# Fill schedule reordered, vector-engine low-part splits deferred by one step, and semaphore counts rebased every second batch

A Trainium2 kernel in raw Bass, reviewed for correctness before it was run.

## The reference

~~~python
import numpy as np
import jax
import jax.numpy as jnp
def _softmax(x, axis=-1):
    return jax.nn.softmax(x, axis=axis)
def _gelu(x):
    return jax.nn.gelu(x, approximate=True)
def _silu(x):
    return jax.nn.silu(x)
def _sigmoid(x):
    return jax.nn.sigmoid(x)
def _layernorm(x, axis=-1, eps=1e-05):
    m = jnp.mean(x, axis=axis, keepdims=True)
    v = jnp.var(x, axis=axis, keepdims=True)
    return (x - m) / jnp.sqrt(v + eps)
def _scatter_add(tgt, idx, src, axis=0):
    return tgt.at[idx].add(src)
def _segment_sum(src, seg, n):
    return jax.ops.segment_sum(src, seg, n)
kernel_name = 'mk_flamingo_gated_d1_seqx_r4_d8269b'
def setup_inputs(seed: int=0):
    np.random.seed(seed)
    _w = jnp.asarray
    def _rec_inputs():
        import jax
        import jax.numpy as jnp
        _rk = jax.random.key(seed)
        x = -0.000929 + 1 * jax.random.normal(jax.random.fold_in(_rk, 1), (16, 256, 256), jnp.float32)
        _lenS = 256 - jax.random.randint(jax.random.fold_in(_rk, 7), (16,), 0, max(1, 256 // 4) + 1, jnp.int32)
        _lenS2 = 77 - jax.random.randint(jax.random.fold_in(_rk, 8), (16,), 0, max(1, 77 // 4) + 1, jnp.int32)
        _ctx_1024P = jax.random.normal(jax.random.fold_in(_rk, 11), (16, 16, 256), jnp.float32)
        _ctx_1024c = jax.random.dirichlet(jax.random.fold_in(_rk, 511), 0.3 * jnp.ones((16,), jnp.float32), (16, 77))
        _ctx_1024t = jnp.einsum('bsk,bkd->bsd', _ctx_1024c, _ctx_1024P)
        _ctx_1024t = _ctx_1024t * jax.lax.rsqrt(jnp.mean(jnp.square(_ctx_1024t)) + 1e-12) * 0.953939
        ctx_1024 = -5.72187e-05 + 0.999849 * (_ctx_1024t + 0.3 * jax.random.normal(jax.random.fold_in(_rk, 611), (16, 77, 256), jnp.float32))
        _g = jax.random.normal(jax.random.fold_in(_rk, 9001), (2, 1), jnp.float32)
        _g = jnp.sign(_g) * jnp.maximum(jnp.abs(_g), 1.0) + (_g == 0) * 1.0
        g_xattn = _g[0]
        g_ffn = _g[1]
        return (x, ctx_1024, g_xattn, g_ffn)
    x, ctx_1024, g_xattn, g_ffn = _rec_inputs()
    def _L0_xattn_setup():
        import jax, jax.numpy as jnp
        import numpy as np
        DIM = 256
        DIM_HEAD = 64
        HEADS = 8
        INNER = DIM_HEAD * HEADS
        EPS = 1e-05
        def _layernorm(x, w, b):
            mu = jnp.mean(x, axis=-1, keepdims=True)
            var = jnp.var(x, axis=-1, keepdims=True)
            return (x - mu) * jax.lax.rsqrt(var + EPS) * w + b
        key = jax.random.key(seed)
        ks = jax.random.split(key, 7)
        b, n_lat, n_med = (16, 64, 1024)
        latents = jax.random.normal(ks[0], (b, n_lat, DIM), dtype=jnp.float32)
        x = jax.random.normal(ks[1], (b, n_med, DIM), dtype=jnp.float32)
        s = 1.0 / np.sqrt(DIM)
        Wq = jax.random.normal(ks[2], (DIM, INNER), dtype=jnp.float32) * s
        Wkv = jax.random.normal(ks[3], (DIM, 2 * INNER), dtype=jnp.float32) * s
        Wo = jax.random.normal(ks[4], (INNER, DIM), dtype=jnp.float32) * (1.0 / np.sqrt(INNER))
        ln_media_w = jnp.ones((DIM,), jnp.float32)
        ln_media_b = jnp.zeros((DIM,), jnp.float32)
        ln_lat_w = jnp.ones((DIM,), jnp.float32)
        ln_lat_b = jnp.zeros((DIM,), jnp.float32)
        return {'latents': latents, 'x': x, 'ln_lat_w': ln_lat_w, 'ln_lat_b': ln_lat_b, 'ln_media_w': ln_media_w, 'ln_media_b': ln_media_b, 'Wq': Wq, 'Wkv': Wkv, 'Wo': Wo}
    _L0_xattn_all = _L0_xattn_setup()
    _L0_xattn_in = {k: v for k, v in _L0_xattn_all.items() if k in ('ln_lat_w', 'ln_lat_b', 'ln_media_w', 'ln_media_b', 'Wq', 'Wkv', 'Wo')}
    del _L0_xattn_all
    def _L0_ffn_setup():
        import jax, jax.numpy as jnp
        import numpy as np
        BITS = 8
        LORA_RANK = 16
        LORA_ALPHA = 32
        SCALING = LORA_ALPHA / LORA_RANK
        def fake_quant_weight(w, bits=BITS):
            qmax = 2.0 ** (bits - 1) - 1
            scale = jnp.max(jnp.abs(w)) / qmax
            wq = jnp.clip(jnp.round(w / scale), -qmax - 1, qmax) * scale
            return w + jax.lax.stop_gradient(wq - w)
        def qat_lora_linear(x, W, b, A, B):
            Wq = fake_quant_weight(W)
            base = jnp.einsum('bsi,oi->bso', x, Wq) + b
            lora = jnp.einsum('bsr,or->bso', jnp.einsum('bsi,ri->bsr', x, A), B)
            return base + SCALING * lora
        key = jax.random.key(seed)
        ks = jax.random.split(key, 9)
        d, f = (256, 1024)
        s_in = 1.0 / np.sqrt(d)
        s_ff = 1.0 / np.sqrt(f)
        return {'hidden_states': jax.random.normal(ks[0], (4, 512, d), jnp.float32), 'W_fc': jax.random.normal(ks[1], (f, d), jnp.float32) * s_in, 'b_fc': jnp.zeros((f,), jnp.float32), 'A_fc': jax.random.normal(ks[2], (LORA_RANK, d), jnp.float32) * s_in, 'B_fc': jnp.zeros((f, LORA_RANK), jnp.float32), 'W_proj': jax.random.normal(ks[3], (d, f), jnp.float32) * s_ff, 'b_proj': jnp.zeros((d,), jnp.float32), 'A_proj': jax.random.normal(ks[4], (LORA_RANK, f), jnp.float32) * s_ff, 'B_proj': jnp.zeros((d, LORA_RANK), jnp.float32)}
    _L0_ffn_all = _L0_ffn_setup()
    _L0_ffn_in = {k: v for k, v in _L0_ffn_all.items() if k in ('W_fc', 'b_fc', 'A_fc', 'B_fc', 'W_proj', 'b_proj', 'A_proj', 'B_proj')}
    del _L0_ffn_all
    return {'x': x, 'ctx_1024': ctx_1024, 'g_xattn': g_xattn, 'g_ffn': g_ffn, 'L0_xattn_ln_lat_w': _L0_xattn_in['ln_lat_w'], 'L0_xattn_ln_lat_b': _L0_xattn_in['ln_lat_b'], 'L0_xattn_ln_media_w': _L0_xattn_in['ln_media_w'], 'L0_xattn_ln_media_b': _L0_xattn_in['ln_media_b'], 'L0_xattn_Wq': _L0_xattn_in['Wq'], 'L0_xattn_Wkv': _L0_xattn_in['Wkv'], 'L0_xattn_Wo': _L0_xattn_in['Wo'], 'L0_ffn_W_fc': _L0_ffn_in['W_fc'], 'L0_ffn_b_fc': _L0_ffn_in['b_fc'], 'L0_ffn_A_fc': _L0_ffn_in['A_fc'], 'L0_ffn_B_fc': _L0_ffn_in['B_fc'], 'L0_ffn_W_proj': _L0_ffn_in['W_proj'], 'L0_ffn_b_proj': _L0_ffn_in['b_proj'], 'L0_ffn_A_proj': _L0_ffn_in['A_proj'], 'L0_ffn_B_proj': _L0_ffn_in['B_proj']}
def reference(x, ctx_1024, g_xattn, g_ffn, L0_xattn_ln_lat_w, L0_xattn_ln_lat_b, L0_xattn_ln_media_w, L0_xattn_ln_media_b, L0_xattn_Wq, L0_xattn_Wkv, L0_xattn_Wo, L0_ffn_W_fc, L0_ffn_b_fc, L0_ffn_A_fc, L0_ffn_B_fc, L0_ffn_W_proj, L0_ffn_b_proj, L0_ffn_A_proj, L0_ffn_B_proj):
    import jax
    import jax.numpy as jnp
    def _L0_xattn_ref(latents, x, ln_lat_w, ln_lat_b, ln_media_w, ln_media_b, Wq, Wkv, Wo):
        import jax, jax.numpy as jnp
        import numpy as np
        DIM = 256
        DIM_HEAD = 64
        HEADS = 8
        INNER = DIM_HEAD * HEADS
        EPS = 1e-05
        def _layernorm(x, w, b):
            mu = jnp.mean(x, axis=-1, keepdims=True)
            var = jnp.var(x, axis=-1, keepdims=True)
            return (x - mu) * jax.lax.rsqrt(var + EPS) * w + b
        lat = _layernorm(latents, ln_lat_w, ln_lat_b)
        med = _layernorm(x, ln_media_w, ln_media_b)
        q = lat @ Wq
        lat_kv = lat @ Wkv
        med_kv = med @ Wkv
        lk, lv = jnp.split(lat_kv, 2, axis=-1)
        mk, mv = jnp.split(med_kv, 2, axis=-1)
        k = jnp.concatenate([lk, mk], axis=1)
        v = jnp.concatenate([lv, mv], axis=1)
        b_, ni, _ = q.shape
        nj = k.shape[1]
        qh = q.reshape(b_, ni, HEADS, DIM_HEAD).transpose(0, 2, 1, 3)
        kh = k.reshape(b_, nj, HEADS, DIM_HEAD).transpose(0, 2, 1, 3)
        vh = v.reshape(b_, nj, HEADS, DIM_HEAD).transpose(0, 2, 1, 3)
        scale = DIM_HEAD ** 0.5
        sim = jnp.einsum('bhid,bhjd->bhij', qh, kh) * scale
        attn = jax.nn.softmax(sim, axis=-1)
        out = jnp.einsum('bhij,bhjd->bhid', attn, vh)
        out = out.transpose(0, 2, 1, 3).reshape(b_, ni, INNER)
        return out @ Wo
    def _L0_ffn_ref(hidden_states, W_fc, b_fc, A_fc, B_fc, W_proj, b_proj, A_proj, B_proj):
        import jax, jax.numpy as jnp
        import numpy as np
        BITS = 8
        LORA_RANK = 16
        LORA_ALPHA = 32
        SCALING = LORA_ALPHA / LORA_RANK
        def fake_quant_weight(w, bits=BITS):
            qmax = 2.0 ** (bits - 1) - 1
            scale = jnp.max(jnp.abs(w)) / qmax
            wq = jnp.clip(jnp.round(w / scale), -qmax - 1, qmax) * scale
            return w + jax.lax.stop_gradient(wq - w)
        def qat_lora_linear(x, W, b, A, B):
            Wq = fake_quant_weight(W)
            base = jnp.einsum('bsi,oi->bso', x, Wq) + b
            lora = jnp.einsum('bsr,or->bso', jnp.einsum('bsi,ri->bsr', x, A), B)
            return base + SCALING * lora
        h = qat_lora_linear(hidden_states, W_fc, b_fc, A_fc, B_fc)
        h = jax.nn.gelu(h, approximate=False)
        h = qat_lora_linear(h, W_proj, b_proj, A_proj, B_proj)
        return h
    x = x + jnp.tanh(g_xattn[0]) * _L0_xattn_ref(_layernorm(x, axis=-1), ctx_1024, L0_xattn_ln_lat_w, L0_xattn_ln_lat_b, L0_xattn_ln_media_w, L0_xattn_ln_media_b, L0_xattn_Wq, L0_xattn_Wkv, L0_xattn_Wo)
    x = x + jnp.tanh(g_ffn[0]) * _L0_ffn_ref(_layernorm(x, axis=-1), L0_ffn_W_fc, L0_ffn_b_fc, L0_ffn_A_fc, L0_ffn_B_fc, L0_ffn_W_proj, L0_ffn_b_proj, L0_ffn_A_proj, L0_ffn_B_proj)
    return x
_drawn_inputs = setup_inputs
def setup_inputs(seed=0):
    import zlib
    import numpy as np
    out = dict(_drawn_inputs(seed))
    spreads = {'L0_xattn_ln_lat_w': (1.0, 0.2),
     'L0_xattn_ln_lat_b': (0.0, 0.1),
     'L0_xattn_ln_media_w': (1.0, 0.2),
     'L0_xattn_ln_media_b': (0.0, 0.1),
     'L0_ffn_b_fc': (0.0, 0.1),
     'L0_ffn_B_fc': (0.0, 0.1),
     'L0_ffn_b_proj': (0.0, 0.1),
     'L0_ffn_B_proj': (0.0, 0.1)}
    factors = {}
    for name, (base, spread) in spreads.items():
        noise = np.random.default_rng([zlib.crc32(name.encode()), seed]).standard_normal(out[name].shape)
        drawn = base * np.exp(spread * noise) if base else spread * noise
        out[name] = jnp.asarray(drawn.astype(out[name].dtype))
    for name, factor in factors.items():
        out[name] = (out[name] * factor).astype(out[name].dtype)
    return out
~~~

## The kernel before

This version passed the check below.

Parts that the change does not touch are left out, as marked.

~~~python
import concourse.bass as bass
from concourse import mybir
from contextlib import ExitStack
F32 = mybir.dt.float32
F32R = mybir.dt.float32r
ALU = mybir.AluOpType
ACT = mybir.ActivationFunctionType
AX = mybir.AxisListType
B, N, D = 16, 256, 256
M = 77
H, DH = 8, 64
INNER = H * DH
F = 1024
RANK = 16
P = 128
DT = D // P
RT = N // P
IT = INNER // P
FT = F // P
KEYS = N + M
KP = KEYS + 1
KT = 3
KROWS = [P, P, M]
SCALE = float(DH) ** 0.5
LORA_SCALE = 2.0
EPS = 1e-5
QMAX = 127.0
ROUND = 1.5 * 2.0 ** 23
STEPS = RT * H
BANKS = 3
FILL = [
    [("PJ", -2, 0, 0)],
    [("PJ", -2, 0, 1), ("PJ", -2, 0, 2)],
    [("PJ", -2, 0, 3)],
    [("V", 0, 2), ("WO", -1, 0)],
    [("WO", -1, 1)],
    [("PJ", -2, 1, 0), ("PJ", -2, 1, 1), ("LN", 1)],
    [("PJ", -2, 1, 2), ("YT", -1)],
    [("PJ", -2, 1, 3), ("XT", 1)],
    [("XS", 1), ("FC", -1)],
    [("K", 1, 0), ("K", 1, 1)],
    [("K", 1, 2)],
    [("Q", 1, 0)],
    [("K", 1, 3)],
    [("Q", 1, 1)],
    [("V", 1, 0)],
    [("V", 1, 1)],
]
PJ_PARTS = 4
FIRST_FILL = [("LN", 1), ("SP", 1, 0), ("XT", 1), ("XS", 1), ("K", 1, 0), ("SP", 1, 1), ("K", 1, 1), ("K", 1, 2),
              ("K", 1, 3), ("SP", 1, 2), ("Q", 1, 0), ("Q", 1, 1), ("V", 1, 0), ("V", 1, 1), ("SP", 1, 3)]
FFN_WEIGHTS = [
# ... lines 53 to 69 left out
BANKS_USED = {"XT": DT, "FC": FT // 2, "WO": 1, "YT": 1, "Q": 1, "K": 1, "V": 1, "LT": 1, "FW": 1}
def with_banks(steps):
    turn, held, result = 0, None, []
    for items in steps:
        result.append([])
        for name, rel, *args in items:
            if name == "PJ":
                if args[1] == 0:
                    held = turn % BANKS
                    turn += 1
                k = held
            else:
                k = turn % BANKS
                turn += BANKS_USED.get(name, 0)
            result[-1].append((name, rel, args, k))
    return result
class Tokens:
    def __init__(self, engine):
        self.engine = engine
        self.taken = {}
    def due(self, sem, n=1):
        count = self.taken.get(sem.name, (sem, 0))[1] + n
        self.taken[sem.name] = (sem, count)
        return count
    def rebase(self):
        for sem, count in self.taken.values():
            self.engine.sem_inc(sem, -count)
        self.taken = {}
def run_iterations(engine, iteration):
    iteration(-1)
    iteration(0)
    iteration(1)
    with engine.Fori(0, (B - 4) // 2) as pair:
        iteration(2 + 2 * pair, steady=True, parity=0)
        iteration(3 + 2 * pair, steady=True, parity=1)
    for b in range(B - 2, B + 2):
        iteration(b)
def plan(b, steady):
    if not steady and b == -1:
        return with_banks([FIRST_FILL])
    steps = FILL
    if not steady and b == 0:
        steps = [fill + extra for fill, extra in zip(FILL, FFN_WEIGHTS)]
    return [[i for i in fill if steady or 0 <= b + i[1] < B] for fill in with_banks(steps)]
def units(b, steady, s):
    def live(u):
        return steady or 0 <= (b if u >= 0 else b - 1) < B
    if not steady and b == -1:
        return False, False, None, False
    return live(s), live(s - 1), (s - 4) % STEPS // 2 if s % 2 == 0 and live(s - 4) else None, live(s - 3)
def gated_layer_kernel(nc, x, ctx_in, g_x, g_f, lat_w, lat_b, med_w, med_b, wq, wkv, wo,
                       w_fc, b_fc, a_fc, bb_fc, w_pj, b_pj, a_pj, bb_pj, out):
    stack = ExitStack()
    with stack:
        def sb(name, shape, dt=F32):
            return stack.enter_context(nc.sbuf_tensor(name, shape, dt))
        def sem(name):
            return stack.enter_context(nc.semaphore(name))
        def next_place():
            return -(-nc.sbuf_base // 32) * 32
        def overlay(name, shape, place):
            return nc.alloc_sbuf_tensor_at(name, shape, F32, offset=place)
        wq_hl = [sb(f"wq_{p}", [P, DT, INNER], F32R) for p in ("hi", "lo")]
        wkv_hl = [sb(f"wkv_{p}", [P, DT, 2 * INNER], F32R) for p in ("hi", "lo")]
# ... lines 134 to 163 left out
        neg_max = sb("neg_max", [P, 4])
        sums = sb("sums", [P, STEPS])
        inv_sums = sb("inv_sums", [P, STEPS])
        probs = [sb(f"probs{r}", [P, KEYS]) for r in range(2)]
        pt_hl = [[sb(f"pt{r}_{p}", [P, KT, N], F32R) for p in ("hi", "lo")] for r in range(2)]
# ... lines 169 to 183 left out
        def flat(t):
            return t[:, :, :].rearrange("p a n -> p (a n)")
        rows_flat = rows[:, :, :, :].rearrange("p a t d -> p (a t d)")
        wkv_in = rows_flat[:, 0:DT * 2 * INNER].rearrange("p (t n) -> p t n", t=DT)
# ... lines 188 to 196 left out
        k_cols, v_cols = slice(0, INNER), slice(INNER, 2 * INNER)
        all_cols = slice(0, None)
        splits = [(wkv_hl, wkv_in, k_cols, None), (wq_hl, wq_in, all_cols, SCALE),
                  (wkv_hl, wkv_in, v_cols, None), (wo_hl, wo_in, all_cols, gates[:, 0:1])]
        s_ps = [stack.enter_context(nc.psum_tensor(f"s_ps{r}", [P, 512], F32)) for r in range(2)]
        pt_ps = [stack.enter_context(nc.psum_tensor(f"pt_ps{r}", [P, 512], F32)) for r in range(2)]
        o_ps = stack.enter_context(nc.psum_tensor("o_ps", [P, 512], F32))
        g_ps = [stack.enter_context(nc.psum_tensor(f"g_ps{r}", [P, 512], F32)) for r in range(BANKS)]
# ... lines 205 to 226 left out
        pt_ready = sem("pt_ready")
        pt_hi_ready = sem("pt_hi_ready")
        pt_split = sem("pt_split")
        o_full = sem("o_full")
        o_hi_ready = sem("o_hi_ready")
        o_split = sem("o_split")
        x1_ready = sem("x1_ready")
        y_ready = sem("y_ready")
# ... lines 235 to 241 left out
        def evacuation(name, parity, args, k):
            bank = g_ps[k]
            if name == "YT":
                return yt_hl[0][:, :, :], yt_hl[1][:, :, :], bank[:, :].rearrange("p (c q) -> p c q", c=DT)
            if name == "Q":
                two = slice(2 * args[0], 2 * args[0] + 2)
                hi, lo = q_hl[parity]
                return hi[:, two, :], lo[:, two, :], bank[:, :].rearrange("p (t n) -> p t n", t=2)
            if name == "K":
                hi, lo = k_hl[parity]
                return hi[:, args[0], :], lo[:, args[0], :], bank[:, 0:KP]
            if name == "FW":
                hl, part, _ = ffn_banks[args[0]]
                source = bank[:, :]
                if hl is w2_hl:
                    source = source.rearrange("p (t d) -> p t d", t=2)
                return part(hl[0]), part(hl[1]), source
            rows = KROWS[args[0]]
            hi, lo = v_hl[parity]
            return hi[0:rows, args[0], :], lo[0:rows, args[0], :], bank[0:rows, :]
        def transposed(u):
            head, t = divmod(u, RT)
            hi, lo = pt_hl[head % 2]
            cols = slice(t * P, (t + 1) * P)
            return hi[:, :, cols], lo[:, :, cols], pt_ps[u % 2][:, 0:KT * P].rearrange("p (c q) -> p c q", c=KT)
        def head_output(head):
            part = slice(DH * (head % 2), DH * (head % 2) + DH)
            hi, lo = ot_hl
            return (hi[part, head // 2, :], lo[part, head // 2, :],
                    o_ps[part, 0:N])
        lora_groups = ((0, 512), (512, F), (F, F + D))
# ... lines 273 to 276 left out
        for f in range(FT // 2):
            ffn_banks.append((w2_hl, lambda w, f=f: w[:, 2 * f:2 * f + 2, :], 7 if f < FT // 4 else 8))
        block = stack.enter_context(nc.Block())
        @block.sync
        def _(sp):
            tok = Tokens(sp)
            def load(b, parity):
                source = b if isinstance(b, int) else None
                xs = x[b] if source is not None else x[bass.ds(b, 1)].rearrange("o n d -> (o n) d")
                cs = ctx_in[b] if source is not None else ctx_in[bass.ds(b, 1)].rearrange("o n d -> (o n) d")
                sp.dma_start(x_in[:, parity, :, :], xs.rearrange("(t p) d -> p t d", p=P)).then_inc(x_loaded[parity], 16)
                sp.dma_start(c_in[0:M, parity, :], cs).then_inc(x_loaded[parity], 16)
            def store(b, t):
                o = out[b] if isinstance(b, int) else out[bass.ds(b, 1)].rearrange("o n d -> (o n) d")
                sp.wait_ge(out_ready, tok.due(out_ready))
                sp.dma_start(o[t * P:(t + 1) * P, :], out_sb[:, t, :]).then_inc(out_sent[t], 16)
            def iteration(b, steady=False, parity=None):
                parity = b % 2 if parity is None else parity
                if steady or b >= 2:
                    store(b - 2, 0)
                if steady or 0 <= b + 1 < B:
                    if steady or b >= 1:
                        sp.wait_ge(x_used, tok.due(x_used))
                    load(b + 1, 1 - parity)
                if not steady and b == -1:
                    for n, (cols, source) in enumerate(((k_cols, wkv), (all_cols, wq), (v_cols, wkv), (all_cols, wo))):
                        sp.dma_start(splits[n][1][:, :, cols],
                                     source.rearrange("(t p) n -> p t n", p=P)[:, :, cols]).then_inc(ld_split[n], 16)
                    sp.dma_start(wfc_in[:, :, :], w_fc.rearrange("(t p) n -> p t n", p=P)).then_inc(ld_wfc, 16)
                    sp.dma_start(wpj_in[:, :, :], w_pj.rearrange("(t p) n -> p t n", p=P)).then_inc(ld_wpj, 16)
                    sp.wait_ge(proj_w_lo, 4)
                    sp.dma_start(lora_a[:, 0:D], a_fc).then_inc(ld_lora_a, 16)
                    sp.dma_start(lora_a[:, D:], a_pj).then_inc(ld_lora_a, 16)
                if steady or b >= 2:
                    store(b - 2, 1)
                tok.rebase()
            run_iterations(sp, iteration)
        @block.gpsimd
        def _(pool):
            tok = Tokens(pool)
            def own():
                return pool_self, tok.due(pool_self)
            nc.gpsimd.memset(ident[:, :], 0.0).then_inc(pool_self, 1)
            nc.gpsimd.memset(minus_half[:, :], -0.5).then_inc(consts_ready, 1)
            pool.wait_ge(*own())
# ... lines 322 to 348 left out
                nc.gpsimd.tensor_scalar(y[:, t, :], x1[:, t, :], neg_mean2[:, t:t + 1], rstd2[:, t:t + 1],
                                        ALU.add, ALU.mult).then_inc(y_ready, 1)
                nc.gpsimd.tensor_tensor(x1b[parity][:, t, :], x1[:, t, :], bpj[:, :], ALU.add).then_inc(x1b_ready, 1)
            def quantised(j, c):
                pool.wait_ge(quant_rounded, 4 * j + c + 1)
                w, q = (wfc_flat, wpj_flat)[j][:, c * 512:(c + 1) * 512], quant[c % 2]
                nc.gpsimd.tensor_tensor(q, q, w, ALU.subtract).then_inc(pool_self, 1)
                pool.wait_ge(*own())
                nc.gpsimd.tensor_tensor(w, q, w, ALU.add).then_inc(quant_ready, 1)
            def iteration(b, steady=False, parity=None):
                parity = b % 2 if parity is None else parity
                for fill in plan(b, steady):
                    for name, rel, args, k in fill:
                        if name == "LN":
                            layer_norm(b + rel, (parity + rel) % 2)
                        elif name == "WO":
                            layer_norm_2((parity + rel) % 2, args[0])
                        elif name == "FC":
                            for i in range(FT // 2):
                                pool.wait_ge(h_hi_ready, tok.due(h_hi_ready))
                                two = slice(2 * i, 2 * i + 2)
                                nc.gpsimd.tensor_tensor(h_hl[1][:, two, :], h[:, two, :], h_hl[0][:, two, :].bitcast(F32),
                                                        ALU.subtract).then_inc(h_split, 1)
                        elif name == "AM":
                            pool.wait_ge(amax_ready, 1)
                            nc.gpsimd.partition_all_reduce(amax_all[:, :], amax[:, :], P,
                                                           bass.bass_isa.ReduceOp.max).then_inc(amax_global, 1)
                        elif name == "QZ":
                            quantised(*args)
                tok.rebase()
            run_iterations(pool, iteration)
        @block.vector
        def _(dve):
            tok = Tokens(dve)
            def own():
                return vector_self, tok.due(vector_self)
            nc.vector.memset(xt[:, :, KEYS:KP], 0.0)
            nc.vector.memset(moments[:, :, :], 0.0).then_inc(vector_self, 1)
            for r in range(2):
# ... lines 388 to 390 left out
            for t in range(RT):
                dve.sem_inc(out_sent[t], 16)
            def lo_of(k, hi, lo, source):
                dve.wait_ge(hi_ready, tok.due(hi_ready))
                nc.vector.tensor_tensor(lo, source, hi.bitcast(F32), ALU.subtract).then_inc(g_free[k], 1)
            def split_weights(n):
                hl, raw, cols, factor = splits[n]
                hi, lo = hl[0][:, :, cols].bitcast(F32), hl[1][:, :, cols]
                dve.wait_ge(proj_w_hi, n + 1)
                if factor is None:
                    nc.vector.tensor_tensor(lo, raw[:, :, cols], hi, ALU.subtract).then_inc(proj_w_lo, 1)
                else:
                    nc.vector.scalar_tensor_tensor(out=lo, in0=raw[:, :, cols], scalar=factor, in1=hi, op0=ALU.mult,
                                                   op1=ALU.subtract).then_inc(proj_w_lo, 1)
            def quantise(j, c):
                w, q = (wfc_flat, wpj_flat)[j][:, c * 512:(c + 1) * 512], quant[c % 2]
                if 4 * j + c >= 2:
                    dve.wait_ge(quant_ready, 4 * j + c - 1)
                nc.vector.tensor_scalar(q, w, qinv[:, j:j + 1], ROUND, ALU.mult, ALU.add).then_inc(vector_self, 1)
                dve.wait_ge(*own())
                nc.vector.tensor_scalar(q, q, ROUND + QMAX, ROUND - QMAX - 1.0, ALU.min, ALU.max).then_inc(vector_self, 1)
                dve.wait_ge(*own())
                nc.vector.tensor_scalar(q, q, ROUND, qscale[:, j:j + 1], ALU.subtract, ALU.mult).then_inc(quant_rounded, 1)
            def quantisation_scale():
                dve.wait_ge(amax_global, 1)
                nc.vector.tensor_scalar(qscale[:, :], amax_all[:, :], 1.0 / QMAX, None, ALU.mult).then_inc(vector_self, 1)
                dve.wait_ge(*own())
                nc.vector.reciprocal(qinv[:, :], qscale[:, :]).then_inc(vector_self, 1)
# ... lines 419 to 442 left out
                nc.vector.bn_stats(stats2[:, t, 1, :], x1[:, t, P:D]).then_inc(vector_self, 1)
                dve.wait_ge(*own())
                nc.vector.bn_aggr(moments2[:, t, :], stats2[:, t, :, :]).then_inc(x1_ready, 1)
            def finish(k, parity, t):
                dve.wait_ge(g_to_vector, tok.due(g_to_vector))
                dve.wait_ge(x1b_ready, tok.due(x1b_ready))
                dve.wait_ge(out_sent[t], tok.due(out_sent[t], 16))
                nc.vector.tensor_tensor(out_sb[:, t, :], g_ps[k][:, 0:D], x1b[parity][:, t, :], ALU.add).then_inc(out_ready, 1)
                nc.vector.memset(scratch[:, t:t + 1], 0.0).then_inc(g_free[k], 1)
            def iteration(b, steady=False, parity=None):
                parity = b % 2 if parity is None else parity
                if not steady and b == -1:
                    dve.wait_ge(ld_small, 16 * 8)
                for s, fill in enumerate(plan(b, steady)):
                    scores, transposes, head, _ = units(b, steady, s)
                    if scores:
                        dve.wait_ge(s_ready, tok.due(s_ready))
                        nc.vector.tensor_reduce(neg_max[:, s % 4:s % 4 + 1], s_ps[s % 2][:, 0:KEYS], AX.X, ALU.max,
                                                negate=True).then_inc(max_ready, 1)
                        dve.wait_ge(exp_ready, tok.due(exp_ready))
                        nc.vector.reciprocal(inv_sums[:, s:s + 1], sums[:, s:s + 1]).then_inc(vector_self, 1)
                        dve.wait_ge(*own())
                        nc.vector.tensor_scalar(probs[s % 2][:, :], probs[s % 2][:, :], inv_sums[:, s:s + 1], None,
                                                ALU.mult).then_inc(p_ready, 1)
                    for name, rel, args, k in fill:
                        pr = (parity + rel) % 2
                        if name == "LN":
                            layer_norm_stats(pr)
                        elif name == "XT":
                            affine_xt(k)
                        elif name == "XS":
                            dve.wait_ge(hi_ready, tok.due(hi_ready))
                            nc.vector.tensor_tensor(xt_hl[1][:, :, :], xt[:, :, :], xt_hl[0][:, :, :].bitcast(F32),
                                                    ALU.subtract).then_inc(xt_split, 1)
                        elif name == "WO":
                            residual(k, pr, args[0])
                        elif name == "PJ":
                            if args[1] == PJ_PARTS - 1:
                                finish(k, pr, args[0])
                        elif name == "FC":
                            for i in range(FT // 2):
                                dve.wait_ge(h_ready, tok.due(h_ready))
# ... lines 485 to 488 left out
                        elif name == "AM":
                            for j, (loaded, raw) in enumerate(((ld_wfc, wfc_flat), (ld_wpj, wpj_flat))):
                                dve.wait_ge(loaded, 16)
                                last = nc.vector.tensor_reduce(amax[:, j:j + 1], raw, AX.X, ALU.max, apply_absolute_value=True)
                            last.then_inc(amax_ready, 1)
                        elif name == "QS":
# ... lines 495 to 497 left out
                        elif name == "LT":
                            a, e = lora_groups[args[0]]
                            dve.wait_ge(g_to_vector, tok.due(g_to_vector))
                            nc.vector.tensor_scalar(lora_bt[:, a:e], g_ps[k][0:RANK, 0:e - a], LORA_SCALE, None,
                                                    ALU.mult).then_inc(g_free[k], 1)
                        elif name == "FW" and args[0] >= 4:
                            hi, lo, source = evacuation(name, pr, args, k)
                            dve.wait_ge(hi_ready, tok.due(hi_ready))
                            nc.vector.scalar_tensor_tensor(out=lo, in0=source, scalar=gates[:, 1:2], in1=hi.bitcast(F32),
                                                           op0=ALU.mult, op1=ALU.subtract).then_inc(g_free[k], 1)
                        else:
                            hi, lo, source = evacuation(name, pr, args, k)
                            lo_of(k, hi, lo, source)
                    if transposes:
                        hi, lo, source = transposed((s - 1) % STEPS)
                        dve.wait_ge(pt_hi_ready, tok.due(pt_hi_ready))
                        nc.vector.tensor_tensor(lo, source, hi.bitcast(F32), ALU.subtract).then_inc(pt_split, 1)
                    if head is not None:
                        hi, lo, source = head_output(head)
                        dve.wait_ge(o_hi_ready, tok.due(o_hi_ready))
                        nc.vector.tensor_tensor(lo, source, hi.bitcast(F32), ALU.subtract).then_inc(o_split, 1)
                tok.rebase()
            dve.wait_ge(gates_ready, 1)
            nc.vector.tensor_scalar(bpj[:, :], bpj[:, :], gates[:, 1:2], None, ALU.mult)
            run_iterations(dve, iteration)
            for t in range(RT):
                dve.wait_ge(out_sent[t], 16)
        @block.scalar
        def _(act):
            tok = Tokens(act)
            with nc.allow_non_contiguous_dma(reason="weights of one element a partition"):
# ... lines 529 to 535 left out
            act.dma_start(lora_b[:, 0:FT, :], bb_fc.rearrange("(t p) r -> p t r", p=P)).then_inc(ld_lora_b, 16)
            act.dma_start(lora_b[:, FT:, :], bb_pj.rearrange("(t p) r -> p t r", p=P)).then_inc(ld_lora_b, 16)
            act.wait_ge(gates_bcast, 2)
            nc.scalar.activation(gates[:, :], amax[:, :], ACT.Tanh).then_inc(gates_ready, 1)
            def split_weights(n):
                hl, raw, cols, factor = splits[n]
                act.wait_ge(ld_split[n], 16)
                nc.scalar.activation(hl[0][:, :, cols], raw[:, :, cols], ACT.Copy,
                                     scale=1.0 if factor is None else factor).then_inc(proj_w_hi, 1)
            def iteration(b, steady=False, parity=None):
                parity = b % 2 if parity is None else parity
                for s, fill in enumerate(plan(b, steady)):
                    scores, transposes, head, _ = units(b, steady, s)
                    if scores:
                        act.wait_ge(max_ready, tok.due(max_ready))
                        nc.scalar.activation(probs[s % 2][:, :], s_ps[s % 2][:, 0:KEYS], ACT.Exp,
                                             bias=neg_max[:, s % 4:s % 4 + 1], accum_out=sums[:, s:s + 1]).then_inc(exp_ready, 1)
                    for name, rel, args, k in fill:
                        if name == "FC":
                            for i in range(FT // 2):
                                act.wait_ge(g_to_scalar, tok.due(g_to_scalar))
# ... lines 557 to 560 left out
                                last.then_inc(h_ready, 1)
                        elif name == "XS":
                            act.wait_ge(xt_ready, tok.due(xt_ready))
                            nc.scalar.activation(xt_hl[0][:, :, :], xt[:, :, :], ACT.Copy).then_inc(hi_ready, 1)
                        elif name == "SP":
                            split_weights(args[0])
                        elif name in ("YT", "Q", "K", "V", "FW"):
                            hi, _, source = evacuation(name, (parity + rel) % 2, args, k)
                            act.wait_ge(g_to_scalar, tok.due(g_to_scalar))
                            gate = gates[:, 1:2] if name == "FW" and args[0] >= 4 else 1.0
                            nc.scalar.activation(hi, source, ACT.Copy, scale=gate).then_inc(hi_ready, 1)
                    if transposes:
                        hi, _, source = transposed((s - 1) % STEPS)
                        act.wait_ge(pt_ready, tok.due(pt_ready))
                        nc.scalar.activation(hi, source, ACT.Copy).then_inc(pt_hi_ready, 1)
                    if head is not None:
                        hi, _, source = head_output(head)
                        act.wait_ge(o_full, tok.due(o_full))
                        nc.scalar.activation(hi, source, ACT.Copy).then_inc(o_hi_ready, 1)
                tok.rebase()
            run_iterations(act, iteration)
        @block.tensor
        def _(pe):
            tok = Tokens(pe)
            busy = {}
            def settle(*ks):
                for k in ks:
                    if k in busy:
                        reader, _ = busy.pop(k)
                        for other in [o for o in busy if busy[o][0] is reader]:
                            busy.pop(other)
                        pe.wait_ge(reader, tok.due(reader))
            def settle_stages(*names):
                for k in range(BANKS):
                    if k in busy and busy[k][1] in names:
                        settle(k)
            def take(k, name):
                settle(k)
                busy[k] = (xt_split if name == "XT" else g_free[k], name)
                return k
            def three_pass(target, stationary, moving, start=True, stop=True):
                (sh, sl), (mh, ml) = stationary, moving
                nc.tensor.matmul(target, sh, mh, start=start, stop=False)
                nc.tensor.matmul(target, sh, ml, start=False, stop=False)
                return nc.tensor.matmul(target, sl, mh, start=False, stop=stop)
            def pair(hl, *index):
                return [t[index] for t in hl]
            def scores(b_parity, u):
                head, t = divmod(u, RT)
                rows = slice(DH * (head % 2), DH * (head % 2) + DH)
                three_pass(s_ps[u % 2][:, 0:KP],
                           pair(q_hl[b_parity], rows, head // 2, slice(t * P, (t + 1) * P)),
                           pair(k_hl[b_parity], rows, head // 2, slice(0, KP))).then_inc(s_ready, 1)
            def transposes(u):
                pe.wait_ge(p_ready, tok.due(p_ready))
# ... lines 616 to 619 left out
                last.then_inc(pt_ready, 1)
            def values(v_parity, head):
                if head == 0:
                    settle_stages("V")
                if head >= 1:
                    pe.wait_ge(o_split, tok.due(o_split))
                for c in range(KT):
                    last = three_pass(o_ps[:, 0:N],
                                      pair(v_hl[v_parity], slice(0, KROWS[c]), c, slice(head // 2 * P, (head // 2 + 1) * P)),
                                      pair(pt_hl[head % 2], slice(0, KROWS[c]), c, slice(0, N)),
                                      start=c == 0, stop=c == KT - 1)
                last.then_inc(o_full, 1)
            def fill_item(item, parity):
                name, rel, args, k = item
                if name in ("Q", "K", "V"):
                    settle_stages("XT")
                elif name == "FC":
                    settle_stages("YT")
                elif name == "FW":
                    settle_stages("LT")
                pr = (parity + rel) % 2
                if name == "XT":
                    pe.wait_ge(xn_ready, tok.due(xn_ready, 3))
                    settle(k, (k + 1) % BANKS)
# ... lines 644 to 650 left out
                elif name in ("Q", "K"):
                    take(k, name)
                    tiles, width, w = (2, N, wq_hl) if name == "Q" else (1, KP, wkv_hl)
                    for j in range(tiles):
                        m = tiles * args[0] + j
# ... lines 656 to 661 left out
                elif name == "V":
                    take(k, name)
                    c = args[0]
                    for t in range(DT):
                        last = three_pass(g_ps[k][0:KROWS[c], :],
                                          pair(xt_hl, slice(0, P), t, slice(c * P, c * P + KROWS[c])),
                                          pair(wkv_hl, slice(0, P), t, slice(INNER, 2 * INNER)),
                                          start=t == 0, stop=t == DT - 1)
                    last.then_inc(g_to_scalar, 1)
                elif name == "WO":
                    if args[0] == 0:
                        pe.wait_ge(o_split, tok.due(o_split))
                    take(k, name)
                    for c in range(IT):
                        last = three_pass(g_ps[k][:, 0:D], pair(ot_hl, slice(0, P), c, slice(args[0] * P, (args[0] + 1) * P)),
                                          pair(wo_hl, slice(0, P), c, slice(0, D)), start=c == 0, stop=c == IT - 1)
                    last.then_inc(g_to_vector, 1)
                elif name == "YT":
# ... lines 680 to 685 left out
                    last.then_inc(g_to_scalar, 1)
                elif name == "FC":
                    for i in range(FT // 2):
                        k = take((item[3] + i) % BANKS, name)
                        for j in range(2):
                            m = 2 * i + j
                            for t in range(DT):
                                last = three_pass(g_ps[k][:, j * N:(j + 1) * N],
                                                  pair(w1_hl, slice(0, P), t, slice(m * P, (m + 1) * P)),
                                                  pair(yt_hl, slice(0, P), t, slice(0, N)),
                                                  start=t == 0, stop=t == DT - 1)
                        last.then_inc(g_to_scalar, 1)
                elif name == "PJ":
                    t, part = args
                    if part == 0:
# ... lines 701 to 703 left out
                    for m in range(part * FT // PJ_PARTS, (part + 1) * FT // PJ_PARTS):
                        last = three_pass(g_ps[k][:, 0:D],
                                          pair(h_hl, slice(0, P), m, slice(t * P, (t + 1) * P)),
                                          pair(w2_hl, slice(0, P), m, slice(0, D)), start=m == 0, stop=m == FT - 1)
                    if part == PJ_PARTS - 1:
                        last.then_inc(g_to_vector, 1)
# ... lines 710 to 719 left out
                elif name == "FW":
# ... lines 721 to 725 left out
                    for j in range(4):
                        target = g_ps[k][:, j * P:(j + 1) * P]
                        if n < 4:
                            f, t = divmod(n, DT)
                            i = 4 * f + j
                            raw = wfc_in[:, i, t * P:(t + 1) * P]
                            a_cols, b_cols = slice(t * P, (t + 1) * P), slice(i * P, (i + 1) * P)
                        else:
                            m, t = 2 * (n - 4) + j // DT, j % DT
                            raw = wpj_in[:, t, m * P:(m + 1) * P]
                            a_cols, b_cols = slice(D + m * P, D + (m + 1) * P), slice(F + t * P, F + (t + 1) * P)
                        nc.tensor.matmul(target, raw, ident[:, :], start=True, stop=False)
                        last = nc.tensor.matmul(target, lora_a[:, a_cols], lora_bt[:, b_cols], start=False, stop=True)
                    last.then_inc(g_to_scalar, 1)
            def iteration(b, steady=False, parity=None):
                parity = b % 2 if parity is None else parity
                if steady or 0 <= b:
                    settle_stages("Q", "K")
                for s, fill in enumerate(plan(b, steady)):
                    run_scores, run_transposes, head, third = units(b, steady, s)
                    if run_scores:
                        scores(parity, s)
                    for item in fill:
                        fill_item(item, parity)
                    if third:
                        pe.wait_ge(pt_split, tok.due(pt_split))
                    if run_transposes:
                        transposes((s - 1) % STEPS)
                    if head is not None:
                        values(parity if s >= 4 else 1 - parity, head)
                tok.rebase()
            pe.wait_ge(consts_ready, 2)
            run_iterations(pe, iteration)
_INS = ['x', 'ctx_1024', 'g_xattn', 'g_ffn', 'L0_xattn_ln_lat_w', 'L0_xattn_ln_lat_b', 'L0_xattn_ln_media_w',
        'L0_xattn_ln_media_b', 'L0_xattn_Wq', 'L0_xattn_Wkv', 'L0_xattn_Wo', 'L0_ffn_W_fc', 'L0_ffn_b_fc',
        'L0_ffn_A_fc', 'L0_ffn_B_fc', 'L0_ffn_W_proj', 'L0_ffn_b_proj', 'L0_ffn_A_proj', 'L0_ffn_B_proj']
def kernel(**inputs):
    import numpy as np
    import concourse.bacc as bacc
    from concourse.bass_utils import run_bass_kernel_spmd
    nc = bacc.Bacc("TRN2", target_bir_lowering=False, num_devices=1)
    arrays, args = {}, []
    for name in _INS:
        a = np.ascontiguousarray(inputs[name])
        arrays[f"in_{name}"] = a
        args.append(nc.dram_tensor(f"in_{name}", a.shape, mybir.dt.from_np(a.dtype), kind="ExternalInput").ap())
    args.append(nc.dram_tensor("out_0", (B, N, D), F32, kind="ExternalOutput").ap())
    gated_layer_kernel(nc, *args)
    result = run_bass_kernel_spmd(nc, [arrays], core_ids=[0])
    return result.results[0]["out_0"]
~~~

## The change

The change shortens the vector engine's critical path in the attention pipeline. The low-part subtractions for transposed probabilities and head outputs move from the end of a step to the next step, just after its max reduction, so they overlap the exponential on the scalar engine. LN, XT and XS are scheduled later and FC earlier, spreading load and keeping FC ahead of the next batch's projections. The token counts are subtracted back once before the loop and once per pair of batches, which saves semaphore instructions on every engine.

~~~diff
--- before.py
+++ after.py
@@ -33,13 +33,13 @@
     [("PJ", -2, 0, 1), ("PJ", -2, 0, 2)],
     [("PJ", -2, 0, 3)],
     [("V", 0, 2), ("WO", -1, 0)],
     [("WO", -1, 1)],
-    [("PJ", -2, 1, 0), ("PJ", -2, 1, 1), ("LN", 1)],
+    [("PJ", -2, 1, 0), ("PJ", -2, 1, 1)],
     [("PJ", -2, 1, 2), ("YT", -1)],
-    [("PJ", -2, 1, 3), ("XT", 1)],
-    [("XS", 1), ("FC", -1)],
-    [("K", 1, 0), ("K", 1, 1)],
+    [("PJ", -2, 1, 3), ("LN", 1), ("FC", -1)],
+    [("XT", 1)],
+    [("XS", 1), ("K", 1, 0), ("K", 1, 1)],
     [("K", 1, 2)],
     [("Q", 1, 0)],
     [("K", 1, 3)],
     [("Q", 1, 1)],
@@ -97,12 +97,12 @@
         self.taken = {}
 def run_iterations(engine, iteration):
     iteration(-1)
     iteration(0)
-    iteration(1)
+    iteration(1, rebase=True)
     with engine.Fori(0, (B - 4) // 2) as pair:
         iteration(2 + 2 * pair, steady=True, parity=0)
-        iteration(3 + 2 * pair, steady=True, parity=1)
+        iteration(3 + 2 * pair, steady=True, parity=1, rebase=True)
     for b in range(B - 2, B + 2):
         iteration(b)
 def plan(b, steady):
     if not steady and b == -1:
@@ -116,8 +116,16 @@
         return steady or 0 <= (b if u >= 0 else b - 1) < B
     if not steady and b == -1:
         return False, False, None, False
     return live(s), live(s - 1), (s - 4) % STEPS // 2 if s % 2 == 0 and live(s - 4) else None, live(s - 3)
+def left_over(b, steady, s):
+    if s == 0:
+        if not steady and b == 0:
+            return False, None
+        _, transposed, head, _ = units(-2 if steady else b - 1, steady, STEPS - 1)
+    else:
+        _, transposed, head, _ = units(b, steady, s - 1)
+    return transposed, head
 def gated_layer_kernel(nc, x, ctx_in, g_x, g_f, lat_w, lat_b, med_w, med_b, wq, wkv, wo,
                        w_fc, b_fc, a_fc, bb_fc, w_pj, b_pj, a_pj, bb_pj, out):
     stack = ExitStack()
     with stack:
@@ -289,9 +297,9 @@
             def store(b, t):
                 o = out[b] if isinstance(b, int) else out[bass.ds(b, 1)].rearrange("o n d -> (o n) d")
                 sp.wait_ge(out_ready, tok.due(out_ready))
                 sp.dma_start(o[t * P:(t + 1) * P, :], out_sb[:, t, :]).then_inc(out_sent[t], 16)
-            def iteration(b, steady=False, parity=None):
+            def iteration(b, steady=False, parity=None, rebase=False):
                 parity = b % 2 if parity is None else parity
                 if steady or b >= 2:
                     store(b - 2, 0)
                 if steady or 0 <= b + 1 < B:
@@ -308,9 +316,10 @@
                     sp.dma_start(lora_a[:, 0:D], a_fc).then_inc(ld_lora_a, 16)
                     sp.dma_start(lora_a[:, D:], a_pj).then_inc(ld_lora_a, 16)
                 if steady or b >= 2:
                     store(b - 2, 1)
-                tok.rebase()
+                if rebase:
+                    tok.rebase()
             run_iterations(sp, iteration)
         @block.gpsimd
         def _(pool):
             tok = Tokens(pool)
@@ -354,9 +363,9 @@
                 w, q = (wfc_flat, wpj_flat)[j][:, c * 512:(c + 1) * 512], quant[c % 2]
                 nc.gpsimd.tensor_tensor(q, q, w, ALU.subtract).then_inc(pool_self, 1)
                 pool.wait_ge(*own())
                 nc.gpsimd.tensor_tensor(w, q, w, ALU.add).then_inc(quant_ready, 1)
-            def iteration(b, steady=False, parity=None):
+            def iteration(b, steady=False, parity=None, rebase=False):
                 parity = b % 2 if parity is None else parity
                 for fill in plan(b, steady):
                     for name, rel, args, k in fill:
                         if name == "LN":
@@ -374,9 +383,10 @@
                             nc.gpsimd.partition_all_reduce(amax_all[:, :], amax[:, :], P,
                                                            bass.bass_isa.ReduceOp.max).then_inc(amax_global, 1)
                         elif name == "QZ":
                             quantised(*args)
-                tok.rebase()
+                if rebase:
+                    tok.rebase()
             run_iterations(pool, iteration)
         @block.vector
         def _(dve):
             tok = Tokens(dve)
@@ -401,8 +411,12 @@
                     nc.vector.tensor_tensor(lo, raw[:, :, cols], hi, ALU.subtract).then_inc(proj_w_lo, 1)
                 else:
                     nc.vector.scalar_tensor_tensor(out=lo, in0=raw[:, :, cols], scalar=factor, in1=hi, op0=ALU.mult,
                                                    op1=ALU.subtract).then_inc(proj_w_lo, 1)
+            def attention_lo(parts, hi_sem, split_sem):
+                hi, lo, source = parts
+                dve.wait_ge(hi_sem, tok.due(hi_sem))
+                nc.vector.tensor_tensor(lo, source, hi.bitcast(F32), ALU.subtract).then_inc(split_sem, 1)
             def quantise(j, c):
                 w, q = (wfc_flat, wpj_flat)[j][:, c * 512:(c + 1) * 512], quant[c % 2]
                 if 4 * j + c >= 2:
                     dve.wait_ge(quant_ready, 4 * j + c - 1)
@@ -448,18 +462,24 @@
                 dve.wait_ge(x1b_ready, tok.due(x1b_ready))
                 dve.wait_ge(out_sent[t], tok.due(out_sent[t], 16))
                 nc.vector.tensor_tensor(out_sb[:, t, :], g_ps[k][:, 0:D], x1b[parity][:, t, :], ALU.add).then_inc(out_ready, 1)
                 nc.vector.memset(scratch[:, t:t + 1], 0.0).then_inc(g_free[k], 1)
-            def iteration(b, steady=False, parity=None):
+            def iteration(b, steady=False, parity=None, rebase=False):
                 parity = b % 2 if parity is None else parity
                 if not steady and b == -1:
                     dve.wait_ge(ld_small, 16 * 8)
                 for s, fill in enumerate(plan(b, steady)):
-                    scores, transposes, head, _ = units(b, steady, s)
+                    scores = units(b, steady, s)[0]
+                    transposed_before, last_head = left_over(b, steady, s)
                     if scores:
                         dve.wait_ge(s_ready, tok.due(s_ready))
                         nc.vector.tensor_reduce(neg_max[:, s % 4:s % 4 + 1], s_ps[s % 2][:, 0:KEYS], AX.X, ALU.max,
                                                 negate=True).then_inc(max_ready, 1)
+                    if transposed_before:
+                        attention_lo(transposed((s - 2) % STEPS), pt_hi_ready, pt_split)
+                    if last_head is not None:
+                        attention_lo(head_output(last_head), o_hi_ready, o_split)
+                    if scores:
                         dve.wait_ge(exp_ready, tok.due(exp_ready))
                         nc.vector.reciprocal(inv_sums[:, s:s + 1], sums[:, s:s + 1]).then_inc(vector_self, 1)
                         dve.wait_ge(*own())
                         nc.vector.tensor_scalar(probs[s % 2][:, :], probs[s % 2][:, :], inv_sums[:, s:s + 1], None,
@@ -507,17 +527,10 @@
                                                            op0=ALU.mult, op1=ALU.subtract).then_inc(g_free[k], 1)
                         else:
                             hi, lo, source = evacuation(name, pr, args, k)
                             lo_of(k, hi, lo, source)
-                    if transposes:
-                        hi, lo, source = transposed((s - 1) % STEPS)
-                        dve.wait_ge(pt_hi_ready, tok.due(pt_hi_ready))
-                        nc.vector.tensor_tensor(lo, source, hi.bitcast(F32), ALU.subtract).then_inc(pt_split, 1)
-                    if head is not None:
-                        hi, lo, source = head_output(head)
-                        dve.wait_ge(o_hi_ready, tok.due(o_hi_ready))
-                        nc.vector.tensor_tensor(lo, source, hi.bitcast(F32), ALU.subtract).then_inc(o_split, 1)
-                tok.rebase()
+                if rebase:
+                    tok.rebase()
             dve.wait_ge(gates_ready, 1)
             nc.vector.tensor_scalar(bpj[:, :], bpj[:, :], gates[:, 1:2], None, ALU.mult)
             run_iterations(dve, iteration)
             for t in range(RT):
@@ -541,9 +554,9 @@
                 hl, raw, cols, factor = splits[n]
                 act.wait_ge(ld_split[n], 16)
                 nc.scalar.activation(hl[0][:, :, cols], raw[:, :, cols], ACT.Copy,
                                      scale=1.0 if factor is None else factor).then_inc(proj_w_hi, 1)
-            def iteration(b, steady=False, parity=None):
+            def iteration(b, steady=False, parity=None, rebase=False):
                 parity = b % 2 if parity is None else parity
                 for s, fill in enumerate(plan(b, steady)):
                     scores, transposes, head, _ = units(b, steady, s)
                     if scores:
@@ -576,9 +589,10 @@
                     if head is not None:
                         hi, _, source = head_output(head)
                         act.wait_ge(o_full, tok.due(o_full))
                         nc.scalar.activation(hi, source, ACT.Copy).then_inc(o_hi_ready, 1)
-                tok.rebase()
+                if rebase:
+                    tok.rebase()
             run_iterations(act, iteration)
         @block.tensor
         def _(pe):
             tok = Tokens(pe)
@@ -736,9 +750,9 @@
                             a_cols, b_cols = slice(D + m * P, D + (m + 1) * P), slice(F + t * P, F + (t + 1) * P)
                         nc.tensor.matmul(target, raw, ident[:, :], start=True, stop=False)
                         last = nc.tensor.matmul(target, lora_a[:, a_cols], lora_bt[:, b_cols], start=False, stop=True)
                     last.then_inc(g_to_scalar, 1)
-            def iteration(b, steady=False, parity=None):
+            def iteration(b, steady=False, parity=None, rebase=False):
                 parity = b % 2 if parity is None else parity
                 if steady or 0 <= b:
                     settle_stages("Q", "K")
                 for s, fill in enumerate(plan(b, steady)):
@@ -752,9 +766,10 @@
                     if run_transposes:
                         transposes((s - 1) % STEPS)
                     if head is not None:
                         values(parity if s >= 4 else 1 - parity, head)
-                tok.rebase()
+                if rebase:
+                    tok.rebase()
             pe.wait_ge(consts_ready, 2)
             run_iterations(pe, iteration)
 _INS = ['x', 'ctx_1024', 'g_xattn', 'g_ffn', 'L0_xattn_ln_lat_w', 'L0_xattn_ln_lat_b', 'L0_xattn_ln_media_w',
         'L0_xattn_ln_media_b', 'L0_xattn_Wq', 'L0_xattn_Wkv', 'L0_xattn_Wo', 'L0_ffn_W_fc', 'L0_ffn_b_fc',
~~~

## The check

The check is the build for the chip, then a run in the instruction-level simulator with its race detector on. The run must end, and the outputs must be finite and agree with the reference within bounds. The ways it can end:

A. it passes
B. a data race: two accesses to the same memory (SBUF, PSUM or DRAM) that nothing orders, a PSUM bank conflict among them
C. a semaphore race: a wait that different increments can meet, or an increment or clear that is not ordered with a wait and can change what the wait sees
D. deadlock or hang: instructions wait on each other for ever, whether the build finds the cycle, the simulator stops, or the run times out
E. NaN or inf turns up in an output or on the way
F. wrong values: finite, but they differ from the reference by more than the check allows
G. a read of memory that was never written or still holds another tile's data, or an access out of bounds
H. the build refuses the kernel: no space, an operand or instruction that the hardware rules do not allow, or a check of the builder such as low-precision accumulation
I. the chip stops the program with an error

## The review, before the run

**Deferred splits.** DVE step s now splits unit s-2. `left_over` at s=0 asks for step 15 of the previous batch, which is unit 14, and `(0 - 2) % 16` is 14. PE at step s waits `pt_split` for unit s-3, which DVE does at step s-1. That wait guards both the rewrite of `pt_ps[(s-1)%2]` and `values` for head (s-4)/2, whose last unit is s-3.

- Head 7 is produced at step 2 and split at DVE step 3, ahead of the fills. PE's `WO` at step 3 waits `o_split`, so there is no cycle.
- Other heads are produced at s, split at s+1 and awaited at s+2.
- In the drain at b=16, units 14 and 15 are split at s=0 and s=1, and heads 6 and 7 at s=1 and s=3. Nothing is left at b=17.
- WAR on `pt_hl` and `ot_hl` still goes through `pt_ready` and `o_full`, which follow the older PE reads in PE order.

**Banks.** The turns give PJ0=0, V2=1, WO=2 and 0, PJ1=1, YT=2, FC=0,1,2,0, XT=1,2, K0=0, K1=1, K2=2, Q0=0, K3=1, Q1=2, V0=0, V1=1. The turn count after XT and FC is 12, as before. No other item enters a PJ bank while it accumulates. `busy` is the same after batch 1 and after the loop body, so the traced waits fit every trip.

**Reordered items.** FC follows PJ(1,3) in PE order, so `h_hl` is rewritten only after PJ has read it. LN still precedes XT on DVE, Pool and PE. In step 9, XS precedes K, and K settles XT through `xt_split`, as in `FIRST_FILL`. `hi_ready`, `g_to_scalar` and `g_to_vector` are produced and consumed in the same plan order. The load still needs `x_used` from WO, well before LN at step 7.

**A doubtful place in batch 0.** XT holds two of three banks until XS, which is now in step 9. If the hidden `FFN_WEIGHTS` entry for step 8 holds two bank users, the second makes PE wait for `xt_split` inside step 8. DVE reaches XS only after PE issues scores(9), so that would deadlock. The entry for step 7 had the same limit before. Eleven bank users over sixteen steps make one per step likely.

**Rebase.** Counts run over batches -1 to 1, then per pair. Each pair consumes what it produces: 32 `pt_hi_ready`, and 32 per `out_sent[t]`. Outstanding tokens such as the deferred unit 14 survive the subtraction and meet the next due of 1. Values stay small.

**Least trusted: the end of DVE.** `dve.wait_ge(out_sent[t], 16)` relied on a rebase after every batch. The four drain batches no longer rebase, and each runs one `finish` per t, with dues of 16, 32, 48 and 64. The last store would bring the count to 80, so the final wait for 16 is already met while the last batch's store may be in flight.

This is a real lapse, since nothing now makes the program wait for that DMA. Within the kernel nothing touches `out` or `out_sb` afterwards, so there is no second access to race with. The DMA's data is correct, and a simulator that drains its DMAs ends with the right output. A check that stops when the engines stop, or that clears semaphores at the end, could object.

**Numerics and shapes.** The operands and arithmetic are unchanged.

A 64%, B 6%, C 7%, D 11%, E 4%, F 4%, G 2%, H 1%, I 1%.

Forecast: A

## The result

The version failed with a semaphore race.

~~~text
SemaphoreRace: The program ends on core 0 but no engine of the core is ordered after these semaphore increments. Wait for each on core 0 before the program ends (a plain Pool drain also waits for Pool's own DMAs):
  semaphore $148 out_sent0: SP (I-152) (incremented it to 80)
  semaphore $149 out_sent1: SP (I-154) (incremented it to 80)
~~~

## The repair

A later version passed the same check. Against the failing version:

~~~diff
--- before.py
+++ after.py
@@ -115,19 +115,19 @@
     def live(u):
         return steady or 0 <= (b if u >= 0 else b - 1) < B
     if not steady and b == -1:
         return False, False, None, False
     return live(s), live(s - 1), (s - 4) % STEPS // 2 if s % 2 == 0 and live(s - 4) else None, live(s - 3)
 def left_over(b, steady, s):
     if s == 0:
         if not steady and b == 0:
             return False, None
-        _, transposed, head, _ = units(-2 if steady else b - 1, steady, STEPS - 1)
+        _, transposed, head, _ = units(b if steady else b - 1, steady, STEPS - 1)
     else:
         _, transposed, head, _ = units(b, steady, s - 1)
     return transposed, head
 def gated_layer_kernel(nc, x, ctx_in, g_x, g_f, lat_w, lat_b, med_w, med_b, wq, wkv, wo,
                        w_fc, b_fc, a_fc, bb_fc, w_pj, b_pj, a_pj, bb_pj, out):
     stack = ExitStack()
     with stack:
         def sb(name, shape, dt=F32):
             return stack.enter_context(nc.sbuf_tensor(name, shape, dt))
@@ -528,19 +528,19 @@
                         else:
                             hi, lo, source = evacuation(name, pr, args, k)
                             lo_of(k, hi, lo, source)
                 if rebase:
                     tok.rebase()
             dve.wait_ge(gates_ready, 1)
             nc.vector.tensor_scalar(bpj[:, :], bpj[:, :], gates[:, 1:2], None, ALU.mult)
             run_iterations(dve, iteration)
             for t in range(RT):
-                dve.wait_ge(out_sent[t], 16)
+                dve.wait_ge(out_sent[t], tok.due(out_sent[t], 16))
         @block.scalar
         def _(act):
             tok = Tokens(act)
             with nc.allow_non_contiguous_dma(reason="weights of one element a partition"):
                 act.dma_start(gates_in[0:1, 0:1], g_x.rearrange("(a n) -> a n", a=1)).then_inc(ld_small, 16)
                 act.dma_start(gates_in[0:1, 1:2], g_f.rearrange("(a n) -> a n", a=1)).then_inc(ld_small, 16)
                 act.dma_start(bpj_in[:, :], b_pj.rearrange("(a n) -> a n", a=1)).then_inc(ld_small, 16)
                 for j, (w, bias) in enumerate(((lat_w, lat_b), (med_w, med_b))):
                     act.dma_start(affine_w[:, j, :], w.rearrange("(t p) -> p t", p=P)).then_inc(ld_small, 16)
~~~

## Which parts matter

Each of these was run through the same check:

- only the part of the repair at lines 124 to 124 (from `_, transposed, head, _ = units(-2 if steady else b - 1, steady, STEPS `) of the failing version: failed with a semaphore race, as before
- only the part of the repair at lines 537 to 537 (from `dve.wait_ge(out_sent[t], 16)`) of the failing version: passed the check

## Why

The fault is in the last two lines of the vector block: `for t in range(RT):` and `dve.wait_ge(out_sent[t], 16)`. The change moved the rebase of the token counts but left this absolute number alone.

**How the counter works.** Each `out_sent[t]` starts with a credit from `dve.sem_inc(out_sent[t], 16)`. Each `finish` takes it with `dve.wait_ge(out_sent[t], tok.due(out_sent[t], 16))`. The matching `store` on SP gives 16 back with `.then_inc(out_sent[t], 16)`. `tok.rebase()` then subtracts what DVE has taken since the last rebase.

**Before the change.** Every iteration with a `finish` waited for 16 and then subtracted 16. After the last iteration the count was 0 until the final store landed, and then 16. The closing wait for 16 could be met only by that store.

**After the change.** Iterations -1 to 1 contain no `finish` or `store`, so the loop is entered with 16. Each of the six loop trips has two finishes, with dues 16 and 32. The rebase subtracts 32 and the two stores add 32, so the credit of 16 is left again.

The four iterations b = 14 to 17 run outside the loop without `rebase=True`, so nothing is subtracted there. For each t the dues are 16, 32, 48 and 64. The four stores raise the count to 32, 48, 64 and 80.

DVE reaches the closing `dve.wait_ge(out_sent[t], 16)` after its own wait for 64, so that wait is already met and orders nothing new. No engine waits for the increment by which the last store raises the count from 64 to 80. The message says exactly this for both counters: SP `incremented it to 80`, and `no engine of the core is ordered after these semaphore increments`. The earlier stores are not listed, because the last `finish` waits for 64.

**The repair.** The closing line becomes `dve.wait_ge(out_sent[t], tok.due(out_sent[t], 16))`. `taken` stands at 64 for each t, so `due` returns 80, a value that only the last store can reach. This is a cure: DVE, and with it the end of the program, now follows the completion of both final output DMAs, one for each t. The run with this part alone passed.

The other part, in `left_over`, replaces `-2 if steady else b - 1` by `b if steady else b - 1`. In the steady case `units` never looks at the value of `b`: `live` returns through `steady or`, and `not steady and b == -1` is false at once. The result is the same, and the run with this part alone failed as before. It has nothing to do with the fault.

Setting `rebase=True` on the last iteration should also make a wait for 16 correct again (not run).

## On a chip

A run on a chip could go wrong if the program is taken as ended while the last batch's two output DMAs are in flight, since the reader of `out` could then see stale rows. By the Trainium skill's page "DMA: Bandwidth & Descriptors", only the full completion count shows that the data has landed, and here nothing waits for that count. Whether the runtime waits for outstanding DMAs at the end is not shown, so actual harm is not established.

## The review in hindsight

The review named the cause and had the numbers right: dues of "16, 32, 48 and 64", and "The last store would bring the count to 80, so the final wait for 16 is already met". It called this the least trusted place and "a real lapse", yet forecast A, with 7% on C.

The sentence "Within the kernel nothing touches `out` or `out_sb` afterwards, so there is no second access to race with" is true, but it answers only for a memory race. The step that went wrong was the weighing after it: the review allowed that a check "that clears semaphores at the end, could object", yet leaned on a simulator that drains its DMAs and did not count the unawaited increment as a semaphore fault in its own right. This check reports a DMA's increment that no engine is ordered after when the program ends, even though no buffer is touched again.

The code gave a hint. In the earlier version the closing loop over `out_sent[t]` guards no later instruction of DVE. Its only purpose is to hold the end of the program until the last stores are done. A change that makes such a wait vacuous removes the one thing it was for.

More chance went to the deadlock over XT and the hidden `FFN_WEIGHTS` entries. The repaired version keeps the same `FILL` and passes, so that worry did not come true. The tracing of the deferred splits, banks and pair counts is not contradicted by any run.

## What to carry to other kernels

When a change moves the point where semaphore counts are reset or rebased, look for every wait with a literal number on those semaphores, above all in code after the loops, and recompute the count that stands there. A final wait must name a value that cannot be reached before every increment it stands for has landed; if an earlier wait already proves it, it orders nothing new. Treat the end of the program as a consumer of every DMA completion, even when no later instruction touches the data.
